# A change to a kernel

A Trainium2 kernel in raw Bass. Each change is traced through the code before it is run; then its result is given, and at the end why.

## The inputs

The reference program's inputs, by name, type and shape:

~~~text
x: float32 [64, 128, 128]
ctx_512: float32 [64, 77, 64]
L0_attn_W_in: float32 [512, 128]
L0_attn_b_in: float32 [512]
L0_attn_W_x: float32 [40, 256]
L0_attn_b_x: float32 [40]
L0_attn_W_dt: float32 [256, 8]
L0_attn_b_dt: float32 [256]
L0_attn_A_log: float32 [256, 16]
L0_attn_D: float32 [256]
L0_attn_W_out: float32 [128, 256]
L0_attn_b_out: float32 [128]
L0_xattn_ln1_g: float32 [128]
L0_xattn_ln1_b: float32 [128]
L0_xattn_ln2_g: float32 [128]
L0_xattn_ln2_b: float32 [128]
L0_xattn_a1_wq: float32 [16, 128, 32]
L0_xattn_a1_wk: float32 [16, 128, 32]
L0_xattn_a1_wv: float32 [16, 128, 32]
L0_xattn_a1_li1_w: float32 [512, 128]
L0_xattn_a1_li1_b: float32 [128]
L0_xattn_a1_lnx_g: float32 [128]
L0_xattn_a1_lnx_b: float32 [128]
L0_xattn_a1_lny_g: float32 [128]
L0_xattn_a1_lny_b: float32 [128]
L0_xattn_a1_ln3_g: float32 [128]
L0_xattn_a1_ln3_b: float32 [128]
L0_xattn_a1_li2_w: float32 [128, 512]
L0_xattn_a1_li2_b: float32 [512]
L0_xattn_a1_li3_w: float32 [512, 128]
L0_xattn_a1_li3_b: float32 [128]
L0_xattn_a2_wq: float32 [16, 128, 32]
L0_xattn_a2_wk: float32 [16, 64, 32]
L0_xattn_a2_wv: float32 [16, 64, 32]
L0_xattn_a2_li1_w: float32 [512, 128]
L0_xattn_a2_li1_b: float32 [128]
L0_xattn_a2_lnx_g: float32 [128]
L0_xattn_a2_lnx_b: float32 [128]
L0_xattn_a2_lny_g: float32 [64]
L0_xattn_a2_lny_b: float32 [64]
L0_xattn_a2_ln3_g: float32 [128]
L0_xattn_a2_ln3_b: float32 [128]
L0_xattn_a2_li2_w: float32 [128, 512]
L0_xattn_a2_li2_b: float32 [512]
L0_xattn_a2_li3_w: float32 [512, 128]
L0_xattn_a2_li3_b: float32 [128]
L0_ffn_W_r: float32 [128, 128]
L0_ffn_W_k: float32 [128, 128]
L0_ffn_W_v: float32 [128, 128]
L0_ffn_mu_r: float32 [128]
L0_ffn_mu_k: float32 [128]
L1_attn_q1_w: float32 [128, 128]
L1_attn_k1_w: float32 [128, 128]
L1_attn_k2_w: float32 [128, 128]
L1_attn_gw_w: float32 [1, 8]
L1_attn_sw_w: float32 [1, 8]
L1_attn_c_proj_w: float32 [128, 128]
L1_xattn_Wq: float32 [128, 128]
L1_xattn_bq: float32 [128]
L1_xattn_Wk: float32 [64, 128]
L1_xattn_bk: float32 [128]
L1_xattn_Wv: float32 [64, 128]
L1_xattn_bv: float32 [128]
L1_xattn_Wo: float32 [128, 128]
L1_xattn_bo: float32 [128]
L1_ffn_centroids: float32 [8, 128]
L1_ffn_gamma: float32 [8, 128]
L1_ffn_beta: float32 [8, 128]
L1_ffn_W1: float32 [8, 512, 128]
L1_ffn_b1: float32 [8, 512]
L1_ffn_W2: float32 [8, 128, 512]
L1_ffn_b2: float32 [8, 128]
~~~

## The kernel

This version passes the check below. Parts that the changes do not touch are left out, as marked.

~~~python
from contextlib import ExitStack
import numpy as np
import concourse.bass as bass
from concourse import mybir
F32 = mybir.dt.float32
BF16 = mybir.dt.bfloat16
ALU = mybir.AluOpType
ACT = mybir.ActivationFunctionType
AX = mybir.AxisListType
T = 128
C = 128
P = 128
GROUP = 4
GT = GROUP * T
EPS = 1e-5
def needed(count):
    return not (isinstance(count, int) and count <= 0)
def bcast(ap, dim, n):
    shape = list(ap.shape)
    return ap.unsqueeze(dim).broadcast_to(shape[:dim] + [n] + shape[dim:])
def by_batch(ap):
    return ap.rearrange("p (b n) -> p b n", b=GROUP)
# ... lines 23 to 27 left out
class Phase:
    def __init__(self, nc, name):
        self.nc, self.name = nc, name
    def __enter__(self):
        self.stack, self.sems = ExitStack(), []
        return self
    def sb(self, name, shape, dt=F32):
        return self.stack.enter_context(self.nc.sbuf_tensor(f"{self.name}_{name}", shape, dt))
    def bank(self, name):
        return self.stack.enter_context(self.nc.psum_tensor(f"{self.name}_{name}", [P, 512], F32))
    def sem(self, name):
        s = self.nc.alloc_semaphore(name=f"{self.name}_{name}")
        self.sems.append(s)
        return s
# ... lines 42 to 48 left out
class Weights:
    def __init__(self):
        self.at, self.n, self.parts = {}, 0, []
    def add(self, name, a):
        a = np.asarray(a)
        assert a.ndim == 2 and a.shape[0] <= P
        self.at[name] = (self.n, a.shape)
        self.parts.append(a)
        self.n += a.shape[1]
    def packed(self):
        out = np.zeros((P, self.n), np.float32)
        for (at, shape), a in zip(self.at.values(), self.parts):
            out[: shape[0], at : at + shape[1]] = a
        return out
    def view(self, tile, name):
        at, (rows, cols) = self.at[name]
        return tile[0:rows, at : at + cols]
# ... lines 66 to 69 left out
    dve.sem_inc(mark, 1)
    for b in range(GROUP):
        dve.bn_aggr(mv[:, b, :], stats[:, b, :]).then_inc(done, 1)
def inv_std(pool, power, mv, rstd, done, base):
    pool.tensor_scalar(rstd, mv[:, :, 1], EPS, None, ALU.add).then_inc(done, 1)
    pool.wait_ge(done, base + 1)
    pool.tensor_tensor(rstd, rstd, power, ALU.pow).then_inc(done, 1)
def normalise(dve, dst, src, mv, rstd):
    for b in range(GROUP):
# ... lines 79 to 111 stand in the diff
        stats = ph.sb("stats", [P, GROUP, 6])
# ... lines 113 to 156 stand in the diff
            sp.dma_start(xT[:, 0, :], env["xT"][:, 0:GT]).then_inc(xT_in[0], 16)
# ... lines 158 to 355 stand in the diff
                    o.then_inc(split, 1)
                    pool.wait_ge(split, at + 3)
                    pool.tensor_tensor(rest[64:96, :], rest[64:96, :], parts[64:96, slot, :], ALU.subtract)\
                        .then_inc(split, 1)
# ... lines 360 to 390 stand in the diff
    D = 32
    HD = 16 * D
    TK = T if own else env["S"]
    CK = C if own else env["CTX"]
    NT = HD // P
    N = NG * GROUP
    SCALE = float(D) ** -0.5
    with Phase(nc, name) as ph:
        wt = ph.sb("wt", [P, w.n])
        V = lambda k: w.view(wt, k)
        ident, wq, wk, wv, wo, bor, gx, bx, gy, by, sel = (V(k) for k in (
            "ident", "wq", "wk", "wv", "wo", "bor", "gx", "bx", "gy", "by", "sel"))
        bias_q, bias_k, bias_v = ph.sb("bias_q", [P, NT]), ph.sb("bias_k", [P, NT]), ph.sb("bias_v", [P, HD])
        pick = ph.sb("pick", [P, 4, P], BF16)
# ... lines 405 to 407 left out
        xT = ph.sb("xT", [P, GT])
# ... lines 409 to 428 left out
        sb = ph.bank("sums")
        pj = [ph.bank(f"proj{i}") for i in range(2)]
        (loaded, bias_mm, folded, power_set, s1_mm, max_ready, split_ready, turn_mm, nmT_ready, s2_mm, exp_ready,
         mask_ready, sum_mm, ln_ready, rinv_ready, pv_mm, oT_ready, out_mm, out_read, vec, pool_step, x1_normed,
         x1_ready, xin_ready, x1b_ready, proj_mm, by_act, by_dve, xc_ready) = (ph.sem(k) for k in (
# ... lines 434 to 437 left out
        ctx_in = [ph.sem(f"ctx_in{i}") for i in range(2)]
        mark = ph.sem("mark")
# ... lines 440 to 444 left out
        NJ = len(jobs)
        FIRST = NJ - 3 * NT
        N_ACT = sum(e == "act" for *_, e in jobs)
        N_DVE = NJ - N_ACT
        VEC = 4 * GROUP
# ... lines 450 to 463 left out
        def bank_free(n, g):
            if n >= 2:
                return emptied(n - 2, g)
            last = NJ - 1 if (NJ - 1) % 2 == n else NJ - 2
            return emptied(last, g - 1)
        def run(eng, head, step):
            head(0, 0, None, None)
            step(0, 0, range(GROUP))
            for g in range(1, NG + 1):
                step(g, g % 2, range(GROUP))
        def there(g, ahead):
            return not isinstance(g, int) or g + ahead < NG
        def lagged(g, p, lag, slot):
            n = g * GROUP + (p - lag)
            if isinstance(n, int) and not 0 <= n < N:
                return None
            return n, (g if p >= lag else g - 1), (p - lag) % GROUP, slot if p >= lag else 1 - slot
        @block.sync
        def _(sp):
            sp.dma_start(wt[:, :], wd).then_inc(loaded, 16)
            if not own:
                def fetch(g, slot):
                    if needed((g - 1) * NJ):
                        sp.wait_ge(proj_mm, (g - 1) * NJ)
                    sp.dma_start(ctx_t[0:TK, slot], env["ctx"][:, bass.ds(g * GROUP, GROUP), :]).then_inc(ctx_in[slot], 16)
# ... lines 489 to 495 left out
        def _(pe):
# ... lines 497 to 500 left out
            pe.matmul(pj[1][:, 0:HD], V("by128"), wv).then_inc(bias_mm, 1)
            pe.wait_ge(folded, FOLDED)
            def job(g, slot, n):
                what, i, _ = jobs[n]
                bank = pj[n % 2]
# ... lines 506 to 534 left out
            def first_scores(n, b, s):
                for j in range(NT):
                    for r in range(4):
                        rows = slice(32 * r, 32 * r + 32)
# ... lines 539 to 541 left out
            def second_scores(n, b, s):
                for j in range(NT):
                    for r in range(4):
                        rows = slice(32 * r, 32 * r + 32)
                        pe.matmul(sc[r][0:TK, j * T:(j + 1) * T], pick[rows, j, 0:TK], nmT[rows, b % 2, :],
                                  start=True, stop=False)
                    for r in range(4):
                        rows = slice(32 * r, 32 * r + 32)
# ... lines 550 to 615 left out
        def _(act):
# ... lines 617 to 619 left out
            def empty(g, slot, n):
# ... lines 621 to 623 left out
                bank = pj[n % 2]
# ... lines 625 to 843 left out
            def step(g, slot, rng):
                for p in rng:
                    if there(g, 1):
                        head(g + 1, 1 - slot, p)
                    if now := lagged(g, p, 4, slot):
                        n, gv, b, s = now
                        pool.wait_ge(out_read, n + 1)
                        pool.tensor_tensor(XC[:, n, :], XC[:, n, :], XB[:, n, :], ALU.add).then_inc(xc_ready, 1)
                    if own and (now := lagged(g, p, 2, slot)):
                        n, _, b, s = now
                        masked(n, b)
            run(pool, lambda g, slot, p, at: head(g, slot, p), step)
def narrow_attention_phase(nc, env, name, wd, w):
    X, NG = env["X"], env["NG"]
    TK, CK = env["S"], env["CTX"]
    D, H = 8, 16
    N = NG * GROUP
    SCALE = float(D) ** -0.5
    N_ACT = 6
    VEC = 2 * GROUP
# ... lines 864 to 866 left out
        V = lambda k: w.view(wt, k)
        ident, wq, wk, wv, wo, sel, own_head = (V(k) for k in ("ident", "wq", "wk", "wv", "wo", "sel", "own_head"))
# ... lines 869 to 871 left out
        pick = ph.sb("pick", [P, 4, P], BF16)
# ... lines 873 to 875 left out
        xT = ph.sb("xT", [P, GT])
# ... lines 877 to 894 left out
        sb = ph.bank("sums")
        pj = [ph.bank(f"proj{i}") for i in range(2)]
# ... lines 897 to 907 left out
        def run(eng, head, step):
            for what in JOBS:
                head(0, 0, what)
            step(0, 0, range(GROUP), True)
            step(1, 1, range(GROUP), True)
            for g in range(2, NG - 1):
                step(g, g % 2, range(GROUP), True)
            step(NG - 1, 1, range(GROUP), False)
            step(NG, 0, range(GROUP), False)
            step(NG + 1, 1, range(2), False)
# ... lines 918 to 921 left out
        def lagged(g, p, lag, slot):
            n = g * GROUP + (p - lag)
            if isinstance(n, int) and not 0 <= n < N:
                return None
            return n, (g if p >= lag else g - 1), (p - lag) % GROUP, slot if p >= lag else 1 - slot
# ... lines 927 to 931 left out
            def fetch(g, slot):
                if needed((g - 1) * 4):
                    sp.wait_ge(proj_mm, (g - 1) * 4)
                sp.dma_start(cT[0:CK, slot], env["ctxT"][:, bass.ds(g * (GROUP * TK), GROUP * TK)])\
                    .then_inc(ctx_in[slot], 16)
# ... lines 937 to 1099 left out
            dve.tensor_tensor(bias_o[:, :], pj[1][:, 0:C], V("bor")[:, 0:C], ALU.add).then_inc(setup, 1)
# ... lines 1101 to 1179 left out
def mlp_phase(nc, env, name, wd, w, last):
    X, XB, XC, NG = env["X"], env["XB"], env["XC"], env["NG"]
    U = 2
    with Phase(nc, name) as ph:
        wt = ph.sb("wt", [P, w.n])
        V = lambda k: w.view(wt, k)
        ident, w2, b2, w3, b3r, g3, be3 = (V(k) for k in ("ident", "w2", "b2", "w3", "b3r", "g3", "be3"))
# ... lines 1187 to 1198 left out
        yp = [ph.bank(f"yp{u}") for u in range(U)]
# ... lines 1200 to 1203 left out
        VEC = 4 * GROUP
# ... lines 1205 to 1325 left out
def channel_mix_phase(nc, env, name, wd, w):
    X, NG = env["X"], env["NG"]
    U = 2
    with Phase(nc, name) as ph:
        wt = ph.sb("wt", [P, w.n])
        V = lambda k: w.view(wt, k)
        ident, wr, wr_prev, wk, wk_prev, wv, mu_r, mu_k = (V(k) for k in (
            "ident", "wr", "wr_prev", "wk", "wk_prev", "wv", "mu_r", "mu_k"))
        xc = ph.sb("xc", [P, U, GROUP, C])
        xT = ph.sb("xT", [P, U, GROUP, T + 1])
# ... lines 1336 to 1349 left out
        VEC = 2 * GROUP + 1
# ... lines 1351 to 1452 left out
def linear_attention_phase(nc, env, name, wd, w):
    X, XC, NG = env["X"], env["XC"], env["NG"]
    H, D = 16, 8
    BIG = 40.0
    N = NG * GROUP
    BH = GROUP * H
    SETUP = 4
    VEC = 2 * GROUP
    PJ, N_ACT, N_DVE = 8, 16, 15
# ... lines 1462 to 1464 left out
        V = lambda k: w.view(wt, k)
        ident, wq, wk, wk2, gw, sw, wo, tri, tri0, up, own_head = (V(k) for k in (
            "ident", "wq", "wk", "wk2", "gw", "sw", "wo", "tri", "tri0", "up", "own_head"))
        neg = ph.sb("neg", [P, P])
        xc = ph.sb("xc", [P, GROUP, C])
        xT = ph.sb("xT", [P, GT])
# ... lines 1471 to 1497 left out
        pj = [ph.bank(f"proj{i}") for i in range(2)]
# ... lines 1499 to 1507 left out
        def run(eng, head, step):
            for half in HALVES:
                head(0, 0, half)
            step(0, 0, True)
            with eng.Fori(1, NG - 2, 2) as g:
                step(g, 1, True)
                step(g + 1, 0, True)
            step(NG - 1, 1, False)
            step(NG, 0, False)
        def lagged(g, p, lag, slot):
            n = g * GROUP + (p - lag)
            if isinstance(n, int) and not 0 <= n < N:
                return None
            return n, (g if p >= lag else g - 1), (p - lag) % GROUP, slot if p >= lag else 1 - slot
# ... lines 1522 to 1852 left out
def experts_phase(nc, env, name, wd, w, out):
    X, NG, E = env["X"], env["NG"], env["E"]
    NF = 4
    F = NF * P
    with Phase(nc, name) as ph:
        wt = ph.sb("wt", [P, w.n])
        V = lambda k: w.view(wt, k)
        ident, cen, gamma, beta, w1, b1, w2, b2, rank = (V(k) for k in (
            "ident", "cen", "gamma", "beta", "w1", "b1", "w2", "b2", "rank"))
# ... lines 1862 to 1864 left out
        xT = ph.sb("xT", [P, GT])
# ... lines 1866 to 1881 left out
        yp = [ph.bank(f"out{i}") for i in range(2)]
# ... lines 1883 to 1891 left out
        VEC = 4 * GROUP
# ... lines 1893 to 1897 left out
        D = NF - A
# ... lines 1899 to 1901 left out
        def run(head, step, tail):
            def go(eng):
                head(0, 0)
                step(0, 0, NG > 1)
                if NG > 2:
                    with eng.Fori(1, NG - 2, 2) as g:
                        step(g, 1, True)
                        step(g + 1, 0, True)
                if NG > 1:
                    step(NG - 1, 1, False)
                tail(NG - 1, 1)
            return go
# ... lines 1914 to 2007 left out
        def _(act):
# ... lines 2009 to 2029 left out
            def step(g, slot, more):
                for e in range(E):
                    i = g * E + e
                    if needed(i - 1):
                        act.wait_ge(y_mm, i - 1)
                    for j in range(NF):
                        if RELU[j] == "act":
                            act.wait_ge(hid_mm, i * NF + j + 1)
                            act.activation(hid[:, e % 2, j, :], hp[j][:, :], ACT.Relu,
                                           bias=bias1[:, e * NF + j:e * NF + j + 1]).then_inc(hid_act, 1)
                    if more:
                        head_part(g + 1, 1 - slot, e)
            run(head, step, lambda g, slot: None)(act)
        @block.vector
        def _(dve):
# ... lines 2045 to 2049 left out
            def head_part(g, slot, e):
# ... lines 2051 to 2061 left out
                if e == 3:
# ... lines 2063 to 2075 left out
                    dve.tensor_tensor(key[:, :, :], key[:, :, :], bcast(rank, 1, GROUP), ALU.mult).then_inc(gate_step, 1)
                    dve.wait_ge(gate_step, at + 3)
                    dve.tensor_reduce(kbest[:, :], key[:, :, :], AX.X, ALU.max).then_inc(gate_step, 1)
# ... lines 2079 to 2090 left out
            def add_expert(i, k, slot):
                dve.wait_ge(y_mm, i + 1)
# ... lines 2093 to 2109 left out
            def step(g, slot, more):
                for e in range(E):
                    i = g * E + e
                    if needed(i - 1):
                        dve.wait_ge(y_mm, i - 1)
# ... lines 2115 to 2136 left out
        def _(pool):
            pool.memset(power[:, :], -0.5).then_inc(power_set, 1)
            pool.wait_ge(power_set, 1)
            def head_part(g, slot, e):
                if e == 0:
                    if needed(g - 1):
                        pool.wait_ge(acc_ready, g - 1)
                    pool.tensor_copy(xc[:, slot], X[:, bass.ds(g * GROUP, GROUP), :]).then_inc(xc_ready, 1)
# ... lines 2145 to 2153 left out
            def step(g, slot, more):
                if not (isinstance(g, int) and g == 0):
                    finish(g - 1)
                if more:
                    head_part(g + 1, 1 - slot, 0)
            run(head, step, lambda g, slot: finish(g))(pool)
PHASES = ("ssm", "self", "mlp1", "cross", "mlp2", "mix", "gla", "narrow", "experts")
def decoder_kernel(nc, dram, weights, NB, S, CTX, E, out, phases=PHASES):
    ctx = ExitStack()
    with ctx:
        X, XB, XC = (ctx.enter_context(nc.sbuf_tensor(n, [P, NB, C], F32)) for n in ("X", "XB", "XC"))
        env = {"X": X, "XB": XB, "XC": XC, "NG": NB // GROUP, "S": S, "CTX": CTX, "E": E}
# ... lines 2166 to 2187 left out
        if "experts" in phases:
            experts_phase(nc, env, "experts", *W("experts"), result)
def columns(v):
    return np.ascontiguousarray(np.asarray(v).reshape(-1, P).T)
def rows(v, times=1):
    return np.tile(np.asarray(v), (P, times))
def tiles(m):
    k = m.shape[0] // P
    return np.ascontiguousarray(np.asarray(m).reshape(k, P, -1).transpose(1, 0, 2)).reshape(P, -1)
def lay_out_weights(i):
    f = {k: np.asarray(v) for k, v in i.items()}
    ident = np.eye(P, dtype=np.float32)
    at = np.arange(P)
    out = {}
    w = out["ssm"] = Weights()
    a = lambda k: f["L0_attn_" + k]
    w.add("ident", ident)
    w.add("w_in", a("W_in").T)
    w.add("b_in", columns(a("b_in")))
    R = a("W_dt").shape[1]
# ... lines 2208 to 2213 stand in the diff
    w.add("b_dt", columns(a("b_dt")))
# ... lines 2215 to 2221 stand in the diff
        a = lambda n: f["L0_xattn_" + k + n]
        flat = lambda m: m.transpose(1, 0, 2).reshape(m.shape[1], -1)
        w.add("ident", ident)
        w.add("wq", flat(a("wq")))
        w.add("wk", flat(a("wk")))
        w.add("wv", flat(a("wv")))
        w.add("wo", tiles(a("li1_w")))
        w.add("bor", rows(a("li1_b")))
        w.add("gx", a("lnx_g")[:, None])
        w.add("bx", a("lnx_b")[:, None])
        w.add("gy", a("lny_g")[:, None])
        w.add("by", a("lny_b")[:, None])
        w.add("by128", np.repeat(a("lny_b")[:, None], P, axis=1))
        w.add("sel", ((at[:, None] % 32 < 8) & (at[:, None] % 4 == np.arange(4)[None, :])).astype(np.float32))
        if kind == "self":
            w.add("g1r", rows(f["L0_xattn_ln1_g"]))
            w.add("be1r", rows(f["L0_xattn_ln1_b"]))
            w.add("mask", (at[:, None] > at[None, :]).astype(np.float32))
# ... lines 2240 to 2292 left out
    E, F, _ = a("W1").shape
# ... lines 2294 to 2314 left out
        w.parts = None
# ... lines 2316 to 2328 left out
~~~

## The check

Each version is built for the chip and then run in the instruction-level simulator with its race detector on. The run must end, and the outputs must be finite and agree with the reference within bounds. A version can fail by a data race, a semaphore race, a deadlock, NaN or inf, wrong values, a read of memory that it has not written, or a refusal by the build. The simulator fills memory that was never written with NaN and refuses most reads of bytes that still belong to an earlier tile. The race detector takes semaphore waits and drains, with what follows from them, as order. Queue order serves between TensorE's matmuls and transposes, except in the row-tile case below; on another engine it does not order a compute instruction's write after an earlier compute instruction's read, whatever the distance. It also counts as data races, when nothing orders them, two engines on one PSUM bank and 32-partition quadrant, reads included; two matmuls from different row tiles of one tiling mode into one bank and quadrant; and two Pool instructions in which different Q7 cores both read or both write the same 16 partitions, the cores being counted from each operand's start partition. A wait on an engine's compute instruction covers its earlier compute instructions. Most reads of SBUF or PSUM bytes last written under another tensor's name are refused, padding included.

## Change 1, to the kernel above

~~~diff
--- before.py
+++ after.py
@@ -79,33 +79,37 @@
         op = dve.tensor_scalar(dst(b), src(b), mv[:, b, 0:1], rstd[:, b:b + 1], ALU.subtract, ALU.mult)
     return op
 def ssm_phase(nc, env, name, wd, w):
-    X, NG = env["X"], env["NG"]
+    X, XB, XC, NG = env["X"], env["XB"], env["XC"], env["NG"]
     N = 16
-    HT = 2 * GT
-    LAGS = 6
+    U = 8
+    UNIT = 4 * GT
+    QUADS = 4 * NG
+    PJ, N_ACT, DT, SPLIT, YS = 10, 9, 4, 5, 2
+    VEC = 2 * GROUP
+    SETUP = 7
     with Phase(nc, name) as ph:
         wt = ph.sb("wt", [P, w.n])
         V = lambda k: w.view(wt, k)
-        ident, w_in, b_in, w_x, b_x, w_dt, b_dt, a_log, d_skip, w_out, bor, pick = (V(k) for k in (
-            "ident", "w_in", "b_in", "w_x", "b_x", "w_dt", "b_dt", "a_log", "d_skip", "w_out", "bor", "pick"))
+        ident, w_in, b_in, w_x, b_x, b_xB, w_dt, b_dt, a_log, d_skip, w_out, bor, pick, block32 = (V(k) for k in (
+            "ident", "w_in", "b_in", "w_x", "b_x", "b_xB", "w_dt", "b_dt", "a_log", "d_skip", "w_out", "bor", "pick",
+            "block32"))
         RX = w_x.shape[1] // 2
         xT = ph.sb("xT", [P, 2, GT])
         xi = ph.sb("xi", [P, 2, 2, GT])
         zs = ph.sb("zs", [P, 2, 2, GT])
         dbc = ph.sb("dbc", [P, GT])
+        Bt = ph.sb("Bt", [P, GROUP * N])
         rest = ph.sb("rest", [P, GT])
         parts = ph.sb("parts", [96, 2, GT], BF16)
-        spread = ph.sb("spread", [96, 32, P], BF16)
+        spread = ph.sb("spread", [96, N, P], BF16)
         dtr = ph.sb("dtr", [P, 2, GT])
         spl = ph.sb("spl", [P, 2, GT])
         delta = ph.sb("delta", [P, 2, 2, GT])
-        dx = ph.sb("dx", [P, 2, 2, GT])
+        dx = ph.sb("dx", [P, 2, GT])
+        dxT = ph.sb("dxT", [P, 2, 2, GROUP, P])
         nega = ph.sb("nega", [P, 2 * N])
-        dA = ph.sb("dA", [P, 2, HT])
-        Bs = ph.sb("Bs", [P, 2, GT])
-        dBx = ph.sb("dBx", [P, 2, HT])
-        h = ph.sb("h", [P, HT])
-        hC = ph.sb("hC", [P, 2, HT])
+        skip = ph.sb("skip", [P, 2, P])
+        dA = ph.sb("dA", [P, 2, UNIT])
         yg = ph.sb("yg", [P, 2, GT])
         xr = ph.sb("xr", [P, GROUP, C])
         r = ph.sb("r", [P, GROUP, C])
@@ -113,44 +117,52 @@
         mv = ph.sb("mv", [P, GROUP, 2])
         rstd = ph.sb("rstd", [P, GROUP])
         power = ph.sb("power", [P, GROUP])
-        bp = [ph.bank(f"b{i}") for i in range(2)]
-        cp = [ph.bank(f"c{i}") for i in range(2)]
+        db = ph.stack.enter_context(nc.psum_tensor(f"{name}_db", [P, UNIT], F32))
         yp = [ph.bank(f"y{i}") for i in range(2)]
+        cp = ph.bank("c")
         pj = ph.bank("pj")
-        op = ph.bank("op")
-        (loaded, x_in, setup, power_set, proj_mm, proj_read, dbc_ready, split, dt_ready, dx_ready,
-         spread_mm, Bs_ready, dA_ready, dBx_ready, h_ready, hC_ready, y_mm, y_step, out_mm, xr_ready, r_ready, vec,
-         pool_step, x_out) = (ph.sem(k) for k in (
-             "loaded", "x_in", "setup", "power_set", "proj_mm", "proj_read", "dbc_ready", "split",
-             "dt_ready", "dx_ready", "spread_mm", "Bs_ready", "dA_ready", "dBx_ready", "h_ready",
-             "hC_ready", "y_mm", "y_step", "out_mm", "xr_ready", "r_ready", "vec", "pool_step", "x_out"))
+        (loaded, x_in, setup, power_set, proj_mm, proj_read, Bt_ready, split, dt_ready, dx_ready, diag_ready, C_mm,
+         C_ready, dA_ready, dB_mm, h_ready, hC_dve, hC_pool, y_mm, y_step, out_mm, xr_ready, r_ready, vec, pool_step,
+         x_out) = (ph.sem(k) for k in (
+             "loaded", "x_in", "setup", "power_set", "proj_mm", "proj_read", "Bt_ready", "split", "dt_ready", "dx_ready",
+             "diag_ready", "C_mm", "C_ready", "dA_ready", "dB_mm", "h_ready", "hC_dve", "hC_pool", "y_mm", "y_step",
+             "out_mm", "xr_ready", "r_ready", "vec", "pool_step", "x_out"))
         xT_in = [ph.sem(f"xT_in{i}") for i in range(2)]
-        PJ = 7
-        DT = 4
-        SPLIT = 5
-        VEC = 2 * GROUP
-        YS = 3
-        SETUP = 4
         mark = ph.sem("mark")
         block = ph.block()
-        def lagged(g, p, lag, slot):
-            i = g * N + (p - lag)
-            if isinstance(i, int) and not 0 <= i < NG * N:
+        def chunked(ap):
+            return ap.rearrange("p (b c t) -> p b c t", b=GROUP, c=4)
+        def by_chunk(ap):
+            return ap.rearrange("p (c b t) -> p b c t", c=4, b=GROUP)
+        def diag(slot, c):
+            return XB[:, 16 * slot + 4 * c:16 * slot + 4 * c + 4, :]
+        def c_wide(q, k):
+            return XB[:, 32 + 16 * (q % 2) + 4 * k:32 + 16 * (q % 2) + 4 * k + 4, :]
+        def states(first, p):
+            return XC[:, first + 16 * (p % 2):first + 16 * (p % 2) + 16, :]
+        def of_batch(tile, b):
+            return tile[:, b * GT:(b + 1) * GT].rearrange("p (k t) -> p k t", k=4)
+        def of_state(ap, k):
+            return ap.rearrange("p (b k) t -> p b k t", k=4)[:, :, k, :]
+        def lagged(g, p, lag):
+            u = g * U + (p - lag)
+            if isinstance(u, int) and not 0 <= u < NG * U:
                 return None
-            return i, (p - lag) % N, slot if p >= lag else 1 - slot
-        def first(g):
-            return isinstance(g, int) and g == 0
-        def run(eng, head, step):
-            for p in range(N):
+            return u, (p - lag) % U, g if p >= lag else g - 1
+        def there(g):
+            return not (isinstance(g, int) and not 0 <= g < NG)
+        def run(eng, head, ahead, step):
+            for p in range(U):
                 head(0, 0, p)
-            step(0, 0, range(N), NG > 1)
-            if NG > 2:
-                with eng.Fori(1, NG - 2, 2) as g:
-                    step(g, 1, range(N), True)
-                    step(g + 1, 0, range(N), True)
-            if NG > 1:
-                step(NG - 1, 1, range(N), False)
-            step(NG, 0, range(LAGS), False)
+            ahead()
+            step(0, 0)
+            with eng.Fori(1, NG - 2, 2) as g:
+                step(g, 1)
+                step(g + 1, 0)
+            step(NG - 1, 1)
+            step(NG, 0)
+        def more(g):
+            return not (isinstance(g, int) and g >= NG - 1)
         @block.sync
         def _(sp):
             sp.dma_start(wt[:, :], wd).then_inc(loaded, 16)
@@ -158,198 +170,285 @@
             sp.dma_start(xT[:, 1, :], env["xT"][:, GT:2 * GT]).then_inc(xT_in[1], 16)
             sp.dma_start(X[:, :, :], env["x"]).then_inc(x_in, 16)
             def fetch(g, slot):
-                sp.wait_ge(proj_mm, (g - 1) * PJ - 3)
+                sp.wait_ge(proj_mm, (g - 2) * PJ + 8)
                 sp.dma_start(xT[:, slot, :], env["xT"][:, bass.ds(g * GT, GT)]).then_inc(xT_in[slot], 16)
-            if NG > 2:
-                with sp.Fori(2, NG - 1, 2) as g:
-                    fetch(g, 0)
-                    fetch(g + 1, 1)
+            with sp.Fori(2, NG - 1, 2) as g:
+                fetch(g, 0)
+                fetch(g + 1, 1)
         @block.tensor
         def _(pe):
             pe.wait_ge(loaded, 16)
             pe.wait_ge(setup, SETUP)
             def head(g, slot, p):
-                if p in (4, 5, 6):
-                    if p == 4:
-                        pe.wait_ge(xT_in[slot], 8 * (g - slot) + 16)
-                    for j in {4: (0,), 5: (1,), 6: (2, 3)}[p]:
-                        if needed(g * PJ + min(j, 2)):
-                            pe.wait_ge(proj_read, g * PJ + min(j, 2))
-                        if j == 3:
-                            if needed(g - 1):
-                                pe.wait_ge(r_ready, g - 1)
-                        pe.matmul((op if j == 3 else pj)[:, :], w_in[:, j * P:(j + 1) * P], xT[:, slot, :])\
-                            .then_inc(proj_mm, 1)
-                if p == 8:
-                    pe.wait_ge(proj_read, g * PJ + 4)
+                at = g * N_ACT
+                if p == 0:
+                    pe.wait_ge(xT_in[slot], 8 * (g - slot) + 16)
+                    for j in range(2):
+                        if needed(at + j):
+                            pe.wait_ge(proj_read, at + j)
+                        pe.matmul(pj[:, :], w_in[:, j * P:(j + 1) * P], xT[:, slot, :]).then_inc(proj_mm, 1)
+                if p == 1:
+                    pe.wait_ge(proj_read, at + 2)
                     pe.matmul(pj[0:RX, :], w_x[:, 0:RX], xi[:, slot, 0, :], start=True, stop=False)
                     pe.matmul(pj[0:RX, :], w_x[:, RX:2 * RX], xi[:, slot, 1, :], start=False, stop=True).then_inc(proj_mm, 1)
-                if p in (10, 11):
-                    j = p - 10
-                    pe.wait_ge(proj_read, g * PJ + 5 + j)
-                    pe.matmul(pj[:, :], w_dt[96:96 + 8, j * P:(j + 1) * P], dbc[96:96 + 8, :]).then_inc(proj_mm, 1)
-            def step(g, slot, rng, more):
-                for p in rng:
-                    if now := lagged(g, p, 0, slot):
-                        i, n, s = now
-                        if n == 0:
-                            pe.wait_ge(split, (g + 1) * SPLIT)
-                        if needed(i - 1):
-                            pe.wait_ge(Bs_ready, i - 1)
-                        pe.matmul(bp[n % 2][:, :], spread[:, n, :], parts[:, s, :]).then_inc(spread_mm, 1)
-                        if needed(i - 1):
-                            pe.wait_ge(hC_ready, i - 1)
-                        pe.matmul(cp[n % 2][:, :], spread[:, N + n, :], parts[:, s, :]).then_inc(spread_mm, 1)
-                    if now := lagged(g, p, 1, slot):
-                        i, n, s = now
-                        if n == 0:
-                            if needed((g if p >= 1 else g - 1) * YS):
-                                pe.wait_ge(y_step, (g if p >= 1 else g - 1) * YS)
-                        pe.wait_ge(hC_ready, i + 1)
-                        for half in range(2):
-                            mm = pe.matmul(yp[half][:, :], ident, hC[:, n % 2, half * GT:(half + 1) * GT],
-                                           start=(n == 0), stop=(n == N - 1))
+                    pe.wait_ge(proj_read, at + 3)
+                    for c in range(4):
+                        for j in range(2):
+                            mm = pe.matmul(pj[:, c * N:(c + 1) * N], xi[:, slot, j, c * P:(c + 1) * P],
+                                           w_x[:, j * RX:j * RX + N], start=(j == 0), stop=(j == 1))
+                    mm.then_inc(proj_mm, 1)
+                if p == 2:
+                    pe.wait_ge(Bt_ready, g + 1)
+                    for j in range(2):
+                        pe.wait_ge(proj_read, at + 3 + j)
+                        pe.matmul(chunked(pj[:, :]), w_dt[96:96 + 8, j * P:(j + 1) * P], by_chunk(dbc[96:96 + 8, :]))\
+                            .then_inc(proj_mm, 1)
+                if p == 5:
+                    for j in range(2):
+                        pe.wait_ge(proj_read, at + 5 + j)
+                        if needed(g - 1):
+                            pe.wait_ge(r_ready, g - 1)
+                        pe.matmul(pj[:, :], w_in[:, (2 + j) * P:(3 + j) * P], xT[:, slot, :]).then_inc(proj_mm, 1)
+                if p == 6:
+                    pe.wait_ge(dx_ready, g + 1)
+                    for j in range(2):
+                        pe.wait_ge(proj_read, at + 7 + j)
+                        for c in range(4):
+                            mm = pe.transpose(pj[:, c * P:(c + 1) * P], dx[:, j, c * P:(c + 1) * P], ident)
+                        mm.then_inc(proj_mm, 1)
+            def c_spread(g, slot, nq, k):
+                n = g * N + 4 * nq + k
+                if needed(n):
+                    pe.wait_ge(C_ready, n)
+                if nq == 0 and k == 0:
+                    pe.wait_ge(split, (g + 1) * SPLIT)
+                pe.matmul(cp[:, :], spread[:, 4 * nq + k, :], parts[:, slot, :]).then_inc(C_mm, 1)
+            def ahead():
+                for k in range(4):
+                    c_spread(0, 0, 0, k)
+            def c_next(g, slot, p, i):
+                nq, k = p // 2 + 1, 2 * (p % 2) + i
+                if nq < 4:
+                    c_spread(g, slot, nq, k)
+                elif more(g):
+                    c_spread(g + 1, 1 - slot, 0, k)
+            def step(g, slot):
+                for p in range(U):
+                    if there(g):
+                        u, nq, half = g * U + p, p // 2, p % 2
+                        if p == 0:
+                            pe.wait_ge(proj_read, (g + 1) * N_ACT)
+                            pe.wait_ge(diag_ready, (g + 1) * GROUP)
+                        if needed(u):
+                            pe.wait_ge(h_ready, u)
+                        for c in range(4):
+                            for b in range(GROUP):
+                                rows = slice(32 * b, 32 * b + 32)
+                                mm = pe.matmul(of_batch(db, b)[:, :, 32 * c:32 * c + 32], dxT[rows, slot, half, c, :],
+                                               diag(slot, c)[rows, nq, :].rearrange("p (k t) -> p k t", k=4))
+                        mm.then_inc(dB_mm, 1)
+                        c_next(g, slot, p, 0)
+                    if now := lagged(g, p, 2):
+                        u, at, gy = now
+                        nq, half = at // 2, at % 2
+                        if nq == 0:
+                            if needed(gy * YS):
+                                pe.wait_ge(y_step, (gy - 1) * YS + half + 1)
+                            pe.matmul(chunked(yp[half][:, :]), skip[:, half, :],
+                                      by_chunk(xi[:, slot if p >= 2 else 1 - slot, half, :]), start=True, stop=False)
+                        pe.wait_ge(hC_dve, u + 1)
+                        pe.wait_ge(hC_pool, u + 1)
+                        for k in range(4):
+                            mm = pe.matmul(yp[half][:, :].rearrange("p (b t) -> p b t", b=GROUP), ident,
+                                           of_state(states(32, at), k), start=False, stop=(nq == 3 and k == 3))
                         mm.then_inc(y_mm, 1)
-                    if p == 2 and not first(g):
+                    if there(g):
+                        c_next(g, slot, p, 1)
+                    if p == 4 and there(g - 1):
                         pe.wait_ge(y_step, g * YS)
+                        if more(g) and there(g):
+                            pe.wait_ge(proj_read, (g + 1) * N_ACT + 5)
                         for b in range(GROUP):
                             for half in range(2):
-                                mm = pe.matmul(op[:, b * C:(b + 1) * C], yg[:, half, b * T:(b + 1) * T],
+                                mm = pe.matmul(pj[:, b * C:(b + 1) * C], yg[:, half, b * T:(b + 1) * T],
                                                w_out[:, half * C:(half + 1) * C], start=(half == 0), stop=(half == 1))
                         mm.then_inc(out_mm, 1)
-                    if more:
+                    if there(g) and more(g):
                         head(g + 1, 1 - slot, p)
-            run(pe, head, step)
+            run(pe, head, ahead, step)
         @block.scalar
         def _(act):
+            act.preload_act_table_set("natural_log_exp_and_others")
             act.wait_ge(loaded, 16)
             act.activation(nega[:, :], a_log, ACT.Exp).then_inc(setup, 1)
+            act.wait_ge(setup, SETUP)
             def head(g, slot, p):
                 at = g * PJ
-                if p in (4, 5):
-                    j = p - 4
-                    act.wait_ge(proj_mm, at + j + 1)
-                    if needed((g - 1) * YS):
-                        act.wait_ge(y_step, (g - 1) * YS)
-                    act.activation(xi[:, slot, j, :], pj[:, :], ACT.Identity, bias=b_in[:, j:j + 1])\
-                        .then_inc(proj_read, 1)
-                if p == 6:
+                if p == 0:
                     for j in range(2):
-                        act.wait_ge(proj_mm, at + 3 + j)
-                        act.activation(zs[:, slot, j, :], (op if j else pj)[:, :], ACT.Silu, bias=b_in[:, 2 + j:3 + j])\
+                        act.wait_ge(proj_mm, at + j + 1)
+                        if needed((g - 2) * U + 2 + j):
+                            act.wait_ge(y_mm, (g - 2) * U + 2 + j)
+                        act.activation(by_chunk(xi[:, slot, j, :]), chunked(pj[:, :]), ACT.Identity, bias=b_in[:, j:j + 1])\
                             .then_inc(proj_read, 1)
-                if p == 8:
-                    act.wait_ge(proj_mm, at + 5)
+                if p == 1:
+                    act.wait_ge(proj_mm, at + 3)
                     if needed(g * SPLIT):
                         act.wait_ge(split, g * SPLIT)
                     act.activation(dbc[0:RX, :], pj[0:RX, :], ACT.Identity, bias=b_x[0:RX, :]).then_inc(proj_read, 1)
-                if p in (10, 11):
-                    j = p - 10
-                    act.wait_ge(proj_mm, at + 6 + j)
-                    if needed(g * DT):
-                        act.wait_ge(dt_ready, g * DT)
-                    act.activation(dtr[:, j, :], pj[:, :], ACT.Identity, bias=b_dt[:, j:j + 1]).then_inc(proj_read, 1)
-                if p == 12:
-                    act.wait_ge(proj_read, at + 7)
+                if p == 2:
+                    for j in range(2):
+                        act.wait_ge(proj_mm, at + 5 + j)
+                        if needed(g * DT):
+                            act.wait_ge(dt_ready, g * DT)
+                        act.activation(dtr[:, j, :], pj[:, :], ACT.Identity, bias=b_dt[:, j:j + 1]).then_inc(proj_read, 1)
+                if p == 3:
+                    act.wait_ge(proj_read, g * N_ACT + 5)
                     act.activation(spl[:, :, :], dtr[:, :, :], ACT.Abs).then_inc(dt_ready, 1)
                     act.wait_ge(dt_ready, g * DT + 1)
                     act.activation(spl[:, :, :], spl[:, :, :], ACT.Exp, scale=-1.0).then_inc(dt_ready, 1)
                     act.wait_ge(dt_ready, g * DT + 2)
                     act.activation(spl[:, :, :], spl[:, :, :], ACT.Ln, bias=1.0).then_inc(dt_ready, 1)
-            def step(g, slot, rng, more):
-                for p in rng:
-                    if now := lagged(g, p, 0, slot):
-                        i, n, s = now
-                        act.wait_ge(spread_mm, 2 * i + 1)
-                        if needed(i - 1):
-                            act.wait_ge(dBx_ready, i - 1)
-                        act.activation(Bs[:, n % 2, :], bp[n % 2][:, :], ACT.Copy).then_inc(Bs_ready, 1)
-                        if n == 0:
-                            act.wait_ge(dt_ready, (g + 1) * DT)
-                        if needed(i - 1):
-                            act.wait_ge(h_ready, i - 1)
-                        for half in range(2):
-                            o = act.activation(
-                                dA[:, n % 2, half * GT:(half + 1) * GT].rearrange("p (b t) -> p b t", b=GROUP)[:, :, 1:T],
-                                by_batch(delta[:, s, half, :])[:, :, 1:T], ACT.Exp,
-                                scale=nega[:, half * N + n:half * N + n + 1])
-                        o.then_inc(dA_ready, 1)
-                    if more:
+                if p == 5:
+                    for j in range(2):
+                        act.wait_ge(proj_mm, at + 7 + j)
+                        if needed((g - 1) * YS):
+                            act.wait_ge(y_step, (g - 1) * YS)
+                        act.activation(zs[:, slot, j, :], pj[:, :], ACT.Silu, bias=b_in[:, 2 + j:3 + j]).then_inc(proj_read, 1)
+                    act.preload_act_table_set("natural_log_exp_and_others")
+                if p == 6:
+                    for j in range(2):
+                        act.wait_ge(proj_mm, at + 9 + j)
+                        if needed((g - 1) * U):
+                            act.wait_ge(dB_mm, (g - 1) * U)
+                        act.activation(dxT[:, slot, j, :, :].rearrange("p c d -> p (c d)"), pj[:, :], ACT.Identity)\
+                            .then_inc(proj_read, 1)
+            def decay(g, slot, p):
+                u, nq, half = g * U + p, p // 2, p % 2
+                if p == 0:
+                    act.wait_ge(dt_ready, (g + 1) * DT)
+                if needed(u - 1):
+                    act.wait_ge(h_ready, u - 1)
+                for k in range(4):
+                    n = half * N + 4 * nq + k
+                    o = act.activation(dA[:, p % 2, :].rearrange("p (b k t) -> p b k t", b=GROUP, k=4)[:, :, k, 1:T],
+                                       by_batch(delta[:, slot, half, :])[:, :, 1:T], ACT.Exp, scale=nega[:, n:n + 1])
+                o.then_inc(dA_ready, 1)
+            def c_copy(g, nq, k):
+                n = g * N + 4 * nq + k
+                act.wait_ge(C_mm, n + 1)
+                last = 2 * (4 * g + nq) - 2
+                if needed(last):
+                    act.wait_ge(hC_pool, last)
+                    act.wait_ge(hC_dve, last)
+                act.activation(c_wide(nq, k).rearrange("p b (c t) -> p b c t", c=4), by_chunk(cp[:, :]), ACT.Copy).then_inc(C_ready, 1)
+            def ahead():
+                decay(0, 0, 0)
+                for k in range(4):
+                    c_copy(0, 0, k)
+            def c_next(g, p, i):
+                nq, k = p // 2 + 1, 2 * (p % 2) + i
+                if nq < 4:
+                    c_copy(g, nq, k)
+                elif more(g):
+                    c_copy(g + 1, 0, k)
+            def step(g, slot):
+                if not there(g):
+                    return
+                for p in range(U):
+                    if p < U - 1:
+                        decay(g, slot, p + 1)
+                    elif more(g):
+                        decay(g + 1, 1 - slot, 0)
+                    c_next(g, p, 0)
+                    if more(g):
                         head(g + 1, 1 - slot, p)
-            act.wait_ge(setup, SETUP)
-            run(act, head, step)
+                    c_next(g, p, 1)
+            run(act, head, ahead, step)
         @block.vector
         def _(dve):
+            dve.memset(dA[:, :, :], 0.0).then_inc(setup, 1)
             dve.wait_ge(loaded, 16)
-            dve.tensor_copy(spread[:, :, :], bcast(pick, 2, P)).then_inc(setup, 1)
-            dve.memset(dA[:, :, :], 0.0).then_inc(setup, 1)
-            dve.wait_ge(setup, 3)
+            dve.tensor_copy(spread[:, :, :], bcast(pick[:, N:2 * N], 2, P)).then_inc(setup, 1)
+            for j in range(2):
+                dve.tensor_scalar(skip[:, j, :], ident, d_skip[:, j:j + 1], None, ALU.mult).then_inc(setup, 1)
+            dve.memset(Bt[:, :], 0.0).then_inc(setup, 1)
+            dve.wait_ge(setup, 6)
             dve.tensor_scalar(nega[:, :], nega[:, :], -1.0, None, ALU.mult).then_inc(setup, 1)
             dve.wait_ge(setup, SETUP)
             def head(g, slot, p):
-                if p == 13:
+                if p == 1:
+                    dve.wait_ge(proj_mm, g * PJ + 4)
+                    if needed(g * GROUP):
+                        dve.wait_ge(diag_ready, g * GROUP)
+                    dve.tensor_tensor(Bt[:, :], pj[:, 0:GROUP * N], b_xB, ALU.add).then_inc(Bt_ready, 1)
+                if p == 4:
                     dve.wait_ge(dt_ready, g * DT + 3)
+                    if needed((g - 1) * U - 1):
+                        dve.wait_ge(dA_ready, (g - 1) * U)
                     dve.scalar_tensor_tensor(delta[:, slot].rearrange("p a t -> p (a t)"),
                                              dtr[:, :, :].rearrange("p a t -> p (a t)"), 0.0,
                                              spl[:, :, :].rearrange("p a t -> p (a t)"), ALU.max, ALU.add)\
                         .then_inc(dt_ready, 1)
-            def step(g, slot, rng, more):
-                for p in rng:
-                    if p == 1 and not first(g):
-                        dve.wait_ge(y_mm, g * N)
-                        for half in range(2):
-                            o = dve.scalar_tensor_tensor(yg[:, half, :], xi[:, 1 - slot, half, :], d_skip[:, half:half + 1],
-                                                         yp[half][:, :], ALU.mult, ALU.add)
-                            o.then_inc(y_step, 1)
-                        dve.wait_ge(y_step, g * YS - 1)
-                        dve.tensor_tensor(yg[:, :, :], yg[:, :, :], zs[:, 1 - slot], ALU.mult).then_inc(y_step, 1)
-                    if now := lagged(g, p, 0, slot):
-                        i, n, s = now
-                        dve.wait_ge(dA_ready, i + 1)
-                        dve.wait_ge(dBx_ready, i + 1)
-                        if needed(i):
-                            dve.wait_ge(hC_ready, i)
-                        dve.tensor_tensor_scan(h[:, :], dA[:, n % 2, :], dBx[:, n % 2, :], 0.0, ALU.mult, ALU.add)\
-                            .then_inc(h_ready, 1)
-                        dve.wait_ge(h_ready, i + 1)
-                        dve.wait_ge(spread_mm, 2 * i + 2)
-                        if needed(i - 1):
-                            dve.wait_ge(y_mm, i - 1)
-                        dve.tensor_tensor(hC[:, n % 2, :].rearrange("p (a t) -> p a t", a=2),
-                                          h[:, :].rearrange("p (a t) -> p a t", a=2),
-                                          bcast(cp[n % 2][:, :], 1, 2), ALU.mult).then_inc(hC_ready, 1)
-                    if p == 3 and not first(g):
+            def step(g, slot):
+                for p in range(U):
+                    if there(g):
+                        u, nq, half = g * U + p, p // 2, p % 2
+                        dve.wait_ge(dB_mm, u + 1)
+                        dve.wait_ge(dA_ready, u + 1)
+                        if needed(u - 1):
+                            dve.wait_ge(hC_pool, u - 1)
+                        dve.tensor_tensor_scan(states(0, p).rearrange("p m t -> p (m t)"), dA[:, p % 2, :], db[:, :], 0.0,
+                                               ALU.mult, ALU.add).then_inc(h_ready, 1)
+                        dve.wait_ge(h_ready, u + 1)
+                        dve.wait_ge(C_ready, g * N + 4 * nq + 4)
+                        if needed(u - 1):
+                            dve.wait_ge(y_mm, u - 1)
+                        dve.tensor_tensor(of_state(states(32, p), 3), of_state(states(0, p), 3), c_wide(nq, 3), ALU.mult)\
+                            .then_inc(hC_dve, 1)
+                    if p in (1, 2) and there(g - 1):
+                        half = p - 1
+                        dve.wait_ge(y_mm, g * U - 1 + half)
+                        if needed(g - 1):
+                            dve.wait_ge(out_mm, g - 1)
+                        dve.tensor_tensor(yg[:, half, :], yp[half][:, :], zs[:, 1 - slot, half, :], ALU.mult)\
+                            .then_inc(y_step, 1)
+                    if p == 5 and there(g - 1):
                         dve.wait_ge(out_mm, g)
                         dve.wait_ge(xr_ready, g)
-                        dve.tensor_tensor(r[:, :, :], by_batch(op[:, :]), xr[:, :, :], ALU.add).then_inc(r_ready, 1)
+                        dve.tensor_tensor(r[:, :, :], by_batch(pj[:, :]), xr[:, :, :], ALU.add).then_inc(r_ready, 1)
                         dve.wait_ge(r_ready, g)
                         row_stats(dve, lambda b: r[:, b, :], stats[:, :, :], mv[:, :, :], vec, (g - 1) * VEC, mark)
-                    if p == 4 and not first(g):
+                    if p == 7 and there(g - 1):
                         dve.wait_ge(pool_step, g * 2)
                         normalise(dve, lambda b: X[:, (g - 1) * GROUP + b, :], lambda b: r[:, b, :], mv[:, :, :], rstd[:, :])\
                             .then_inc(x_out, 1)
-                    if more:
+                    if there(g) and more(g):
                         head(g + 1, 1 - slot, p)
-            run(dve, head, step)
+            run(dve, head, lambda: None, step)
         @block.gpsimd
         def _(pool):
             pool.memset(power[:, :], -0.5).then_inc(power_set, 1)
             pool.wait_ge(power_set, 1)
             pool.wait_ge(x_in, 16)
             pool.wait_ge(loaded, 16)
+            pool.wait_ge(setup, SETUP)
             def head(g, slot, p):
                 at = g * SPLIT
-                if p == 9:
-                    pool.wait_ge(proj_read, g * PJ + 5)
-                    if needed((g - 1) * 2 * N):
-                        pool.wait_ge(spread_mm, (g - 1) * 2 * N)
+                if p == 1:
+                    pool.wait_ge(proj_read, g * N_ACT + 3)
+                    if needed((g - 1) * N):
+                        pool.wait_ge(C_mm, (g - 1) * N)
                     pool.sem_inc(mark, 1)
                     pool.tensor_copy(parts[:, slot, :], dbc[0:96, :]).then_inc(split, 1)
                     pool.wait_ge(split, at + 1)
                     for q in (32, 64):
                         o = pool.tensor_tensor(rest[q:q + 32, :], dbc[q:q + 32, :], parts[q:q + 32, slot, :], ALU.subtract)
                     o.then_inc(split, 1)
+                if p == 2:
                     pool.wait_ge(split, at + 2)
+                    if needed(g):
+                        pool.wait_ge(hC_pool, (g - 1) * U + p + 1)
                     pool.sem_inc(mark, 1)
                     for q in (32, 64):
                         o = pool.tensor_copy(parts[q:q + 32, slot, :], rest[q:q + 32, :])
@@ -360,31 +459,48 @@
                     pool.wait_ge(split, at + 4)
                     pool.sem_inc(mark, 1)
                     pool.tensor_copy(parts[64:96, slot, :], rest[64:96, :]).then_inc(split, 1)
-                    pool.wait_ge(split, at + 5)
-                if p == 14:
+                if p in (3, 4):
+                    pool.wait_ge(split, at + SPLIT)
+                    pool.wait_ge(Bt_ready, g + 1)
+                    if needed((g - 1) * U):
+                        pool.wait_ge(dB_mm, (g - 1) * U)
+                    for c in ((0, 1) if p == 3 else (2, 3)):
+                        pool.tensor_tensor(diag(slot, c).rearrange("p q (k t) -> p (q k) t", k=4),
+                                           bcast(Bt[:, c * N:(c + 1) * N], 2, 32), bcast(block32, 1, N), ALU.mult)\
+                            .then_inc(diag_ready, 1)
+                if p == 5:
                     pool.wait_ge(dt_ready, (g + 1) * DT)
-                    pool.tensor_tensor(dx[:, slot], delta[:, slot], xi[:, slot], ALU.mult).then_inc(dx_ready, 1)
-            def step(g, slot, rng, more):
-                for p in rng:
-                    if now := lagged(g, p, 0, slot):
-                        i, n, s = now
-                        if n == 0:
-                            pool.wait_ge(dx_ready, g + 1)
-                        pool.wait_ge(Bs_ready, i + 1)
-                        if needed(i - 1):
-                            pool.wait_ge(h_ready, i - 1)
-                        pool.tensor_tensor(dBx[:, n % 2, :].rearrange("p (a t) -> p a t", a=2), dx[:, s],
-                                           bcast(Bs[:, n % 2, :], 1, 2), ALU.mult).then_inc(dBx_ready, 1)
-                    if p == 1 and not first(g):
-                        pool.tensor_tensor(xr[:, :, :], X[:, bass.ds((g - 1) * GROUP, GROUP), :], by_batch(bor), ALU.add)\
-                            .then_inc(xr_ready, 1)
-                    if p == 3 and not first(g):
+                    if needed(g * PJ):
+                        pool.wait_ge(proj_mm, g * PJ)
+                    for j in range(2):
+                        o = pool.tensor_tensor(by_chunk(dx[:, j, :]), chunked(delta[:, slot, j, :]),
+                                               by_chunk(xi[:, slot, j, :]), ALU.mult)
+                    o.then_inc(dx_ready, 1)
+            def step(g, slot):
+                for p in range(U):
+                    if there(g):
+                        u, nq = g * U + p, p // 2
+                        if p in (2, 3) and more(g):
+                            pool.wait_ge(split, (g + 1) * SPLIT + (2 if p == 2 else SPLIT))
+                        pool.wait_ge(h_ready, u + 1)
+                        pool.wait_ge(C_ready, g * N + 4 * nq + 4)
+                        if needed(u - 1):
+                            pool.wait_ge(y_mm, u - 1)
+                        pool.tensor_tensor(
+                            states(32, p).rearrange("p (b k) t -> p b k t", k=4)[:, :, 0:3, :],
+                            states(0, p).rearrange("p (b k) t -> p b k t", k=4)[:, :, 0:3, :],
+                            XB[:, 32 + 16 * (nq % 2):48 + 16 * (nq % 2), :].rearrange("p (k b) t -> p b k t", k=4)[:, :, 0:3, :],
+                            ALU.mult).then_inc(hC_pool, 1)
+                    if p == 3 and there(g - 1):
+                        pool.tensor_tensor(xr[:, :, :], X[:, bass.ds((g - 1) * GROUP, GROUP), :], bcast(bor, 1, GROUP),
+                                           ALU.add).then_inc(xr_ready, 1)
+                    if p == 6 and there(g - 1):
                         pool.wait_ge(vec, g * VEC)
                         pool.sem_inc(mark, 1)
                         inv_std(pool, power[:, :], mv[:, :, :], rstd[:, :], pool_step, (g - 1) * 2)
-                    if more:
+                    if there(g) and more(g):
                         head(g + 1, 1 - slot, p)
-            run(pool, head, step)
+            run(pool, head, lambda: None, step)
 def wide_attention_phase(nc, env, name, wd, w, kind):
     X, XB, XC, NG = env["X"], env["XB"], env["XC"], env["NG"]
     own = kind == "self"
@@ -2208,6 +2324,7 @@
     order = np.concatenate([np.arange(R, R + 32)] * 3 + [np.arange(R)])
     w.add("w_x", tiles(a("W_x")[order].T))
     w.add("b_x", a("b_x")[order][:, None])
+    w.add("b_xB", rows(a("b_x")[R:R + 16], GROUP))
     w_dt = np.zeros((P, a("W_dt").shape[0]), np.float32)
     w_dt[96:96 + R] = a("W_dt").T
     w.add("w_dt", w_dt)
@@ -2215,7 +2332,8 @@
     w.add("a_log", tiles(a("A_log")))
     w.add("d_skip", columns(a("D")))
     w.add("w_out", tiles(a("W_out").T))
-    w.add("bor", rows(a("b_out"), GROUP))
+    w.add("bor", rows(a("b_out")))
+    w.add("block32", (at[:, None] % 32 == np.arange(32)[None, :]).astype(np.float32))
     w.add("pick", (at[:96, None] % 32 == np.arange(32)[None, :]).astype(np.float32))
     for kind, k in (("self", "a1_"), ("cross", "a2_")):
         w = out[kind] = Weights()
~~~

### Trace

1. Hunks in order. ssm_phase header: XB and XC become scratch; U=8 units per group, UNIT=2048, PJ=10, N_ACT=9, SETUP=7. Buffers: `Bt`, `dxT`, `skip` new; `dA` grows to [P,2,2048]; `Bs`, `dBx`, `h`, `hC` go. PSUM: `db` of 4 banks, `yp` 2, `cp`, `pj`. Helpers for (b c t) and (c b t) orders. `run` and `lagged` are rewritten. sp's fetch wait changes. PE, Act, DVE and Pool streams are rewritten. Weights: `b_xB` and `block32` added, `bor` narrowed.

2. Space. PSUM: 4+2+1+1 = 8 banks. SBUF phase bytes with wt at about 1657 columns (6.6 KB): dA 16 KB, xi, zs, delta, dxT 8 KB each, the rest small, about 92 KB. XB indices reach 32+16+16 = 64, and XC likewise, so NB must be at least 64; NB is not printed. With 64, X, XB, XC add 98,304 bytes, about 190 KB against 208 KiB. It fits.

3. Setup counts. DVE: dA memset 1, spread 1, skip 2, Bt 1 = 5; Act `nega` = 6. `dve.wait_ge(setup, 6)` needs every one of them, then the negation makes 7 = SETUP. No other mix reaches 6.

4. Projection counters. `proj_mm`: xi 2, dbc 3, B 4, dt 6, z 8, transposes 10. `proj_read`: 2, 3, 5, 7, 9. Act waits at+1, +2, +3, +5, +6, +7, +8, +9, +10, which match. The B product goes to DVE instead: PE's p==2 waits `Bt_ready, g + 1` before it overwrites pj, so DVE and PE stay apart in that bank.

5. Does `out` in pj collide with head(g+1)? At p=4 PE waits `proj_read, (g + 1) * N_ACT + 5`, so dtr has been read. z at p=5 waits `r_ready, g-1` with head's g one larger, thus DVE's read in this step. In step NG no head runs; `y_step, NG*2` comes from DVE after its earlier pj read in step NG-1. Closed at both ends.

6. Layout. xi is stored (c b t), so columns c*128..+128 give partition 32b+t in B and in the transposed dx. The matmul on rows 32b of `dxT` with `diag(slot,c)[rows, nq, :]` yields dx*B at (k, 32c+t) in bank b. State 4nq+k agrees with `n = half * N + 4 * nq + k` and with spread index 4nq+k, whose pick columns N..2N are the C rows. parts inherits (c b t), and `by_chunk(cp[:, :])` undoes it. dt is undone in the matmul, dx remade by `by_chunk(dx[:, j, :])`. Consistent.

7. Row tiles: four K=32 tiles run in `db`. Do two share a bank? `of_batch(db, b)` spans columns 512b..512b+511, bank b only, and tile b always writes bank b. The increment on the last is sound, as the Trainium skill's TensorE page states that matmuls complete in program order. start clears bits and not data, so the earlier 32-column pieces remain. The K=8 tile at row 96 writes pj only, next to full-height matmuls with waits between.

8. Scan, unit u. It reads db (`dB_mm, u + 1`); PE rewrites db after `h_ready, u`. It writes states(0), shared with u-2: Pool's read is closed by `hC_pool, u - 1`. Is DVE's own read of u-2 ordered? Queue order does not serve. At u-1 DVE waited `h_ready, u`, the scan of u-1, issued after the product of u-2, and that wait covers it. The scan has one PSUM input, which is legal. dA's t=0 columns stay 0 from the memset, so each (b,k) run restarts.

9. Products. Pool writes k 0..2 and DVE k 3, into states(32), after `y_mm, u - 1` (unit u-2 consumed). PE waits both `hC_dve` and `hC_pool` at u+1. C copies: quad Q reuses the area of Q-2, whose units end at count 2Q-2; `last = 2 * (4 * g + nq) - 2` is equal, on both semaphores. For Q=1 it is 0, harmless.

10. yp. Last y unit of half 0 is 8g-2, count 8g-1; DVE waits `g * U - 1 + half`. The restart at p=2, 3 waits `(gy - 1) * YS + half + 1`, exactly that read. For g=1 this is 1 and 2. Skip is diag(D) times xi in the order b c t, with start=True over the whole bank.

11. Double buffers. xi of g overwrites g-2: `y_mm` (g-2)*8+2+j lies past skip matmul j, and PE had earlier waited dx_ready. delta: `dA_ready, (g - 1) * U`, after dx through dB and dxT. dxT and diag: `dB_mm, (g - 1) * U`. dx: `proj_mm, g * PJ`. dtr and spl: `dt_ready, g * DT`. zs: `y_step, (g-1)*YS`. parts: `C_mm, (g - 1) * N`. Bt: `diag_ready, g * GROUP`. xT: `(g - 2) * PJ + 8`, z having been computed. yg: `out_mm, g - 1`.

12. Q7 cores. The q=32 and q=64 pieces run on cores 0 and 1 against partitions that cores 2 to 5 serve in full-height work. The split is now broken by step work between head p=1 and p=2. Before the p=2 product Pool waits split +2; head p=2 waits `hC_pool, (g - 1) * U + p + 1`, for head 2 the value 11 = 8*1+3, the product at p=2 of step 1. The p=3 product waits the full SPLIT. In the first head, no product stands between and p=3 waits `at + SPLIT`. All three borders hold.

13. xr in step NG: Pool has no product wait there. The previous reader is DVE's r at p=5 of step NG-1; Pool waited `h_ready` for p=7 of that step, which covers it. rstd and mv go through `vec` and `pool_step`.

14. Deadlock, middle step g. Act p copies C, then head(p), then copies C again. PE spreads twice before its head(p), the second waiting only on Act's first copy. DVE unit 6 needs Act's copy after head 5, which needs PE's head 5, which needs r from DVE p=5: earlier in DVE's stream. Act head 6 needs dx from Pool p=5, which needs delta from DVE p=4. Act's copies at p=6 need units up to 5 only. Pool's vec at p=6 needs DVE p=5. No cycle. At the start, `ahead` spreads need split from Pool's head 2 and Act copies after decay 0, which needs DVE's head 4; all come before.

15. Last trips: `lagged` at step NG gives units 8NG-2 and 8NG-1 at p=0 and 1, then None. Act returns. Counts agree. `preload_act_table_set` has its definition outside the printed lines; the Exp/Ln set is named as it should be, and Silu is followed by a reload.

16. Weighing: no fault has been found. The riskiest new access is the scan's rewrite of XC states shared by DVE and Pool, closed by `hC_pool, u - 1` and DVE's own `h_ready` wait; the second is Pool's shifted pieces, closed by the split and hC_pool waits. Left over are NB and builder rules on three-free-dimension operands. The forecast is a pass.

Verdict before the run: it passes the check (chance of passing: 81 in 100).

### Result

The version passed the check. It also gave the right result on a Trainium2 chip.

## Why change 1 passed

A near version failed with a data race:

~~~text
RaceCondition: Serialization hazard (Pool instruction with Q7 core 0 reading SBUF partitions 64-79 then Pool instruction with Q7 core 4 reading SBUF partitions 64-79): the earlier instruction is Pool instruction #13 and engine Pool is only synchronized with Pool instructions through #12 when the current instruction issues; two Q7 cores both reading, or both writing, the same 16 SBUF partitions at the same time can corrupt data and hang the Pool engine (seen on trn2 hardware). Make the Pool engine wait for the earlier instruction's completion before it issues the current one.
Earlier instruction:
[cut]
~~~

From that version to this one (the hunks that bear on the fault; 8 others are left out):

~~~diff
--- before.py
+++ after.py
@@ -237,9 +242,9 @@
                         if needed(u):
                             pe.wait_ge(h_ready, u)
-                        for turn in range(GROUP):
-                            for i in range(4):
-                                b, rows = (i + turn) % GROUP, slice(32 * i, 32 * i + 32)
-                                mm = pe.matmul(of_batch(db, b)[:, :, 32 * i:32 * i + 32], dxT[rows, slot, half, b, :],
-                                               diag(slot, b)[rows, nq, :].rearrange("p (k t) -> p k t", k=4))
+                        for c in range(4):
+                            for b in range(GROUP):
+                                rows = slice(32 * b, 32 * b + 32)
+                                mm = pe.matmul(of_batch(db, b)[:, :, 32 * c:32 * c + 32], dxT[rows, slot, half, c, :],
+                                               diag(slot, c)[rows, nq, :].rearrange("p (k t) -> p k t", k=4))
                         mm.then_inc(dB_mm, 1)
                         c_next(g, slot, p, 0)
@@ -442,4 +448,6 @@
                 if p == 2:
                     pool.wait_ge(split, at + 2)
+                    if needed(g):
+                        pool.wait_ge(hC_pool, (g - 1) * U + p + 1)
                     pool.sem_inc(mark, 1)
                     for q in (32, 64):
@@ -453,10 +461,11 @@
                     pool.tensor_copy(parts[64:96, slot, :], rest[64:96, :]).then_inc(split, 1)
                 if p in (3, 4):
+                    pool.wait_ge(split, at + SPLIT)
                     pool.wait_ge(Bt_ready, g + 1)
                     if needed((g - 1) * U):
                         pool.wait_ge(dB_mm, (g - 1) * U)
-                    for b in ((0, 1) if p == 3 else (2, 3)):
-                        pool.tensor_tensor(diag(slot, b).rearrange("p q (k t) -> p (q k) t", k=4),
-                                           bcast(Bt[:, b * N:(b + 1) * N], 2, 32), bcast(block32, 1, N), ALU.mult)\
+                    for c in ((0, 1) if p == 3 else (2, 3)):
+                        pool.tensor_tensor(diag(slot, c).rearrange("p q (k t) -> p (q k) t", k=4),
+                                           bcast(Bt[:, c * N:(c + 1) * N], 2, 32), bcast(block32, 1, N), ALU.mult)\
                             .then_inc(diag_ready, 1)
                 if p == 5:
@@ -464,9 +473,14 @@
                     if needed(g * PJ):
                         pool.wait_ge(proj_mm, g * PJ)
-                    pool.tensor_tensor(dx[:, :, :], delta[:, slot], xi[:, slot], ALU.mult).then_inc(dx_ready, 1)
+                    for j in range(2):
+                        o = pool.tensor_tensor(by_chunk(dx[:, j, :]), chunked(delta[:, slot, j, :]),
+                                               by_chunk(xi[:, slot, j, :]), ALU.mult)
+                    o.then_inc(dx_ready, 1)
             def step(g, slot):
                 for p in range(U):
                     if there(g):
                         u, nq = g * U + p, p // 2
+                        if p in (2, 3) and more(g):
+                            pool.wait_ge(split, (g + 1) * SPLIT + (2 if p == 2 else SPLIT))
                         pool.wait_ge(h_ready, u + 1)
                         pool.wait_ge(C_ready, g * N + 4 * nq + 4)
~~~

The change holds mainly because Pool's shifted 32-row pieces are fenced from its full-height work. By the settled rule, cores count from the operand's start partition. So core 0 of a piece starting at 64 reads partitions 64-79, which belong to core 4 of an operand starting at 0.

The near version's message shows exactly that order: core 0 first, then core 4, with no wait on Pool #13. Its low number points to the first head. There the likely pair is `pool.tensor_copy(parts[64:96, slot, :], rest[64:96, :])`, then the first `diag` product, which reads `Bt` and `block32` from partition 0. The old wait for split `at + 5` had gone. `Bt_ready` is DVE's signal and says nothing about Pool's own copy. Now `pool.wait_ge(split, at + SPLIT)` stands between them.

The interleaved steps have the other borders. `pool.wait_ge(hC_pool, (g - 1) * U + p + 1)` closes product before piece. `(g + 1) * SPLIT + (2 if p == 2 else SPLIT)` closes piece before product.

The near version's `b, rows = (i + turn) % GROUP, ...` also sent different row tiles into one PSUM bank. The check counts that as a race and the Trainium skill's PSUM page calls it a collision, but this message does not report it. Now row tile `b` writes only its own bank of `db`.

The trace in hindsight. The forecast was right. Step 12 decided it: it names the shifted pieces, the cores concerned and all three borders, and gets the middle value right (11 completed products after p=2 of step 1). Step 7 closes the row-tile hazard, one bank per tile. Step 16 ranks the scan's rewrite of XC above the Pool pieces, though the near run failed on the pieces; both had been closed. Step 2 rested on NB, which is not printed, step 15 on the left-out `preload_act_table_set`, and step 16 left the builder's operand rules open. The pass settles these for the tested build: it fits, the preload is accepted and the operands with three free dimensions are legal. The chip run separately gave the right result.

To carry over. When Pool work on operands starting at partition 32 or 64 is interleaved with full-height Pool work, check every border in both directions, the first head included, for a wait on Pool's own completion. When row tiles share a PSUM tensor, check that each tile keeps to its own bank.
